# Top-2 mixture-of-experts feed-forward, attention, then a second mixture-of-experts feed-forward

A Trainium2 kernel in raw Bass, and a series of changes to it. Each change is traced through the code, then its result is given.

The kernel keeps the tokens in `X`, normalises and routes them in `NB` blocks of 512, and scatters each token's two weighted copies into per-expert rows of `pairs`. `experts` then streams `NT` tiles of 128 rows through eight `XS` and `YO` slots: sync loads, the tensor engine turns and multiplies, scalar and vector engines finish each stage, and Pool scatters the result rows. An attention block and a second routing follow, then `experts` runs again with its counts offset by `NT`. `rolled` writes the edge steps of a loop out, where it has any, and puts the rest in a `Fori`, while `At` gives each step its index, slot and number of earlier uses. Semaphores counted per block or tile order the engines, and each phase is its own `nc.Block()`.

## The inputs

The reference program's inputs, by name, type and shape:

~~~text
L0_attn_batch: float32 [16, 512, 128]
L0_attn_Wq: float32 [128, 128]
L0_attn_bq: float32 [128]
L0_attn_Wk: float32 [128, 128]
L0_attn_bk: float32 [128]
L0_attn_Wv: float32 [128, 128]
L0_attn_bv: float32 [128]
L0_attn_Wo: float32 [128, 128]
L0_attn_bo: float32 [128]
L0_ffn_router_DE: float32 [128, 8]
L0_ffn_w_in_shared_FD: float32 [256, 128]
L0_ffn_w_out_shared_DF: float32 [128, 256]
L0_ffn_w_swiglu_FD: float32 [256, 128]
L0_ffn_w_in_eDF: float32 [8, 128, 256]
L0_ffn_w_swiglu_eDF: float32 [8, 128, 256]
L0_ffn_w_out_eFD: float32 [8, 256, 128]
~~~

## The kernel

This version passes the check below. Parts that the changes do not touch are left out, as marked.

~~~python
from contextlib import ExitStack
import concourse.bass as bass
from concourse import mybir
F32 = mybir.dt.float32
F32R = mybir.dt.float32r
BF16 = mybir.dt.bfloat16
I32 = mybir.dt.int32
U32 = mybir.dt.uint32
ACT = mybir.ActivationFunctionType
ALU = mybir.AluOpType
AXX = mybir.AxisListType.X
P = 128
BT = 4
TOPK = 2
EPS = 1e-5
ds = bass.ds
class Steps:
    def __init__(self, eng, sem, n=0):
        self.eng, self.sem, self.base, self.n, self.last = eng, sem, 0, n, None
    def did(self, ins):
        ins.then_inc(self.sem, 1)
        self.n += 1
        self.last = None
        return ins
    def signals(self, ins, sem, count):
        ins.then_inc(sem, 1)
        self.last = sem, count
    def mark(self):
        return self.last or (self.sem, self.base + self.n)
    def settle(self):
        self.eng.wait_ge(*self.mark())
    def enter(self, turn, per_turn):
        self.before = self.base + self.n
        self.base, self.n = self.before + turn * per_turn, 0
    def leave(self, turns, per_turn):
        assert self.n == per_turn, f"steps in a turn of the loop: {self.n}, not {per_turn}"
        self.base, self.n = self.before + turns * per_turn, 0
class At:
    def __init__(self, i, buf, uses, total):
        self.i, self.buf, self.uses = i, buf, uses
        self.live = not isinstance(i, int) or 0 <= i < total
def rolled(eng, total, ahead, behind, body, steps=None, per_turn=0, n=2, peel=0):
    first = -(-max(behind, peel) // n) * n
    turns = (total - ahead - first) // n
    def peeled(i):
        body(lambda k: At(i + k, (i + k) % n, (i + k) // n, total))
    for i in range(-ahead, first):
        peeled(i)
    with eng.Fori(0, turns) as r:
        if steps:
            steps.enter(r, per_turn)
        for u in range(n):
            body(lambda k: At(first + r * n + (u + k), (first + u + k) % n, r + (first + u + k) // n, total))
        if steps:
            steps.leave(turns, per_turn)
    for i in range(first + turns * n, total + behind):
        peeled(i)
def wait(eng, sem, value):
    if not isinstance(value, int) or value > 0:
        eng.wait_ge(sem, value)
def macaron(nc, batch, wq, bq, wk, bk, wv, bv, wo, bo, router, w_in_sh, w_out_sh, w_sw_sh,
            w_in_e, w_sw_e, w_out_e, out):
    B, S, D = batch.shape
    E, _, F = w_in_e.shape
    N = B * S
    T = N // P
    NB = T // BT
    W = BT * P
    G = S // P
    FC = F // P
    assert D == P and S == W and FC == 2 and E == 8
    CAP = N + P
    SLOTS = 8
    NT = -(-(TOPK * T + E - 1) // SLOTS) * SLOTS
    DUMMY = 8
    assert NT - TOPK * T <= DUMMY
    ROW = D + 1
    PADS = TOPK * N
    SCALE = float(D) ** -0.5
    x_t = batch.rearrange("b (j p) d -> p (b j) d", p=P)
    out_t = out.rearrange("b (j p) d -> p (b j) d", p=P)
    pairs = nc.dram_tensor("pairs", [E * CAP + DUMMY * P, ROW], F32).ap()
    results = nc.dram_tensor("results", [PADS + (E + DUMMY) * P, D], F32).ap()
    results_t = results[0:PADS, :].rearrange("(k t p) d -> p k t d", k=TOPK, p=P)
    with ExitStack() as ctx:
        def sb(name, shape, dt=F32):
            return ctx.enter_context(nc.sbuf_tensor(name, shape, dt))
        def sem(name):
            return ctx.enter_context(nc.semaphore(name))
        def sems(name, n):
            return [sem(f"{name}{i}") for i in range(n)]
        bank = [ctx.enter_context(nc.psum_tensor(f"bank{i}", [P, 512], F32)) for i in range(8)]
        X = sb("X", [P, T, D])
        XTR = sb("XTR", [P, N])
        XTH = sb("XTH", [P, 2, W], F32R)
        XTL = sb("XTL", [P, 2, W], F32R)
        WEH = sb("WEH", [P, E * 2 * F], F32R)
        WEL = sb("WEL", [P, E * 2 * F], F32R)
        WOE = sb("WOE", [P, E * FC * D])
        SHH = sb("SHH", [P, 2 * F], F32R)
        SHL = sb("SHL", [P, 2 * F], F32R)
        WOS = sb("WOS", [P, FC, D])
        WT4 = sb("WT4", [P, 4, D])
        RT = sb("RT", [P, E])
# ... lines 105 to 129 left out
        XN = sb("XN", [P, 2, BT, D])
        XT32 = sb("XT32", [P, 2, W])
        ST = sb("ST", [P, 2, BT, 6])
        MV = sb("MV", [P, 2, BT, 2])
        MEAN = sb("MEAN", [P, T])
        VAR = sb("VAR", [P, T])
        STD = sb("STD", [P, T])
        SD = sb("SD", [P, 2, BT])
        RST = sb("RST", [P, 2, BT])
        RSTD = sb("RSTD", [P, T])
        SC = sb("SC", [P, BT, E])
        TOP = sb("TOP", [P, 2, BT, 8])
        TOPI = sb("TOPI", [P, BT, 8], U32)
        TNH = sb("TNH", [P, 2, BT, TOPK])
        GATE = sb("GATE", [P, 2, BT, TOPK])
        HOT = sb("HOT", [P, BT, TOPK, E])
        HOTB = sb("HOTB", [P, BT, E], BF16)
        RANK = sb("RANK", [P, BT, E])
        PICK = sb("PICK", [P, BT, TOPK, E])
        POS = sb("POS", [P, 2, BT, TOPK], U32)
        PAY = sb("PAY", [P, 2, TOPK, BT, ROW])
# ... lines 151 to 160 left out
        XS = view(0, SLOTS, ROW)
        YO = view(SLOTS * ROW, SLOTS, D)
        SSG = view(0, FC, W)
        SHH_T = view(FC * W, FC, W)
        AN = view(0, BT, D)
        AXT = view(512, W)
        QT = view(1024, W)
        KT = view(1536, W)
        PT = view(2048, 2, W)
        OT = view(3072, W)
        SHT = view(2048, 2 * F)
        XSH = sb("XSH", [P, 2, P], F32R)
        XSL = sb("XSL", [P, 2, P], F32R)
        SG = sb("SG", [P, 2, F])
        H = sb("H", [P, 2, F])
        HT = sb("HT", [P, 2, F])
        Y2 = sb("Y2", [P, 2, TOPK, BT, D])
        big = sb("big", [P, 2, BT, W])
        V = sb("V", [P, 2, G, D])
        NM = sb("NM", [P, 2, BT, G])
        SUM = sb("SUM", [P, 2, BT, G])
# ... lines 182 to 201 left out
        stored = sems("stored", 2)
        def wait_apart(eng, *waits):
            for s, v in waits:
                wait(eng, s, v)
            eng.memset(spare_v[:, :], 0.0)
        def pool_apart(pool, which, n, *waits):
            for s, v in waits:
                wait(pool, s, v)
            wait(pool, k[which], n)
            word = spare_p[:, 0:1] if which == "carried_s" else spare_p[:, 1:2]
            pool.tensor_tensor(word, spare_p[:, 2:3], spare_p[:, 2:3], ALU.add).then_inc(k[which], 1)
        def x_block(b):
            return X[:, ds(BT * b.i, BT), :] if not isinstance(b.i, int) else X[:, BT * b.i:BT * b.i + BT, :]
        def cut(buf, at, size):
            return buf[:, at:at + size] if isinstance(at, int) else buf[:, ds(at, size)]
# ... lines 217 to 220 left out
        def chunk(ap, j):
            return ap[:, j * P:(j + 1) * P]
# ... lines 223 to 227 left out
        with nc.Block() as block:
            @block.sync
            def _(sp):
                st3 = stage.rearrange("p (e g f) -> p e g f", e=E, g=2)
                sp.dma_start(st3[:, :, 0, :], w_in_e.rearrange("e d f -> d e f")).then_inc(k["weights_loaded"], 16)
                sp.dma_start(st3[:, :, 1, :], w_sw_e.rearrange("e d f -> d e f")).then_inc(k["weights_loaded"], 16)
                sp.dma_start(WOE[:, :].rearrange("p (e c d) -> p e c d", e=E, c=FC),
                             w_out_e.rearrange("e (c p) d -> p e c d", p=P)).then_inc(k["weights_loaded"], 16)
                sp.wait_ge(k["consts"], 1)
                sp.dma_start(pairs[E * CAP:E * CAP + DUMMY * P, :].rearrange("(e p) r -> p e r", p=P),
                             pad_rows[:, :, :]).then_inc(k["pads_written"], 16)
                sp.wait_ge(k["weights_loaded"], 48)
                sp.wait_ge(k["pads_written"], 16)
            @block.scalar
            def _(act):
                small = k["small_loaded"]
                act.dma_start(wst[:, 0:2, :],
                              w_in_sh.rearrange("(c p) d -> p c d", p=P)).then_inc(small, 16)
                act.dma_start(wst[:, 2:4, :], w_sw_sh.rearrange("(c p) d -> p c d", p=P)).then_inc(small, 16)
                act.dma_start(wst[:, 4:6, :].rearrange("p c d -> p (c d)"), w_out_sh).then_inc(small, 16)
                for n, w in enumerate((wq, wk, wv, wo)):
                    act.dma_start(XN[:, 0, n, :], w).then_inc(small, 16)
                act.dma_start(RT[:, :], router).then_inc(small, 16)
                act.dma_start(bq_s[:, :], bq.rearrange("(d a) -> d a", a=1)).then_inc(small, 16)
                act.dma_start(bk_s[:, :], bk.rearrange("(d a) -> d a", a=1)).then_inc(small, 16)
                act.dma_start(bias_row[:, 0, :], bv.rearrange("(a d) -> a d", a=1)).then_inc(small, 16)
                act.dma_start(bias_row[:, 1, :], bo.rearrange("(a d) -> a d", a=1)).then_inc(small, 16)
                act.wait_ge(small, 12 * 16)
                act.activation(bq_s[:, :], bq_s[:, :], ACT.Copy, scale=SCALE).then_inc(act_s, 1)
            @block.gpsimd
            def _(pool):
                st = Steps(pool, pool_s)
                for m, v in ((ident, 0.0), (before, 1.0), (ones, 1.0), (one_row, 1.0), (eps_c, EPS), (spare_p, 0.0), (pad_rows, 0.0),
                             (upto, 1.0)):
                    st.did(pool.memset(m[tuple(slice(None) for _ in m.shape)], v))
                st.did(pool.iota(ints[:, 0:E], pattern=[[P, E]], base=PADS + E * P, channel_multiplier=1))
                st.settle()
                st.did(pool.affine_select(out=ident[:, :], in_=ident[:, :], compare_op=ALU.not_equal, fill=1.0,
                                          base=0, pattern=[[-1, P]], channel_multiplier=1))
                st.did(pool.affine_select(out=before[:, :], in_=before[:, :], compare_op=ALU.is_gt, fill=0.0,
                                          base=0, pattern=[[1, P]], channel_multiplier=-1))
                st.did(pool.affine_select(out=upto[:, :, :], in_=upto[:, :, :], compare_op=ALU.is_ge, fill=0.0,
                                          base=0, pattern=[[1, E], [-1, E]], channel_multiplier=0))
                pool.tensor_copy(pad_rows[:, :, D:D + 1].bitcast(I32), ints[:, 0:E].unsqueeze(2)).then_inc(k["consts"], 1)
                st.did(pool.iota(dest[:, :, :], pattern=[[N, TOPK], [P, T]], base=0, channel_multiplier=1))
                st.did(pool.iota(tile_i[:, :], pattern=[[1, NT]], base=0, channel_multiplier=0))
                st.did(pool.iota(ints[:, E:2 * E], pattern=[[1, E]], base=0, channel_multiplier=0))
                st.settle()
                st.did(pool.tensor_copy(tile_no[:, :], tile_i[:, :]))
                st.did(pool.tensor_copy(expert_no[:, :], ints[:, E:2 * E]))
                pool.wait_ge(k["consts"], 1)
                st.settle()
                st.did(pool.iota(ints[:, 0:E], pattern=[[CAP, E]], base=0, channel_multiplier=0))
                st.settle()
                st.did(pool.tensor_copy(region[:, :], ints[:, 0:E]))
                st.did(pool.tensor_copy(next_row[:, :], ints[:, 0:E]))
                st.settle()
                st.did(pool.iota(ints[:, 0:1], pattern=[[0, 1]], base=0, channel_multiplier=1))
                st.settle()
                st.did(pool.tensor_copy(part_no[:, :], ints[:, 0:1]))
                st.settle()
                pool.wait_ge(k["pads_written"], 16)
                st.did(pool.iota(ints[:, 0:E], pattern=[[P, E]], base=PADS, channel_multiplier=1))
                st.settle()
                st.did(pool.tensor_copy(pad_rows[:, :, D:D + 1].bitcast(I32), ints[:, 0:E].unsqueeze(2)))
                st.settle()
            @block.tensor
            def _(pe):
                pe.wait_ge(k["small_loaded"], 12 * 16)
                pe.wait_ge(pool_s, 12)
                for c in range(4):
                    pe.transpose(chunk(bank[0], c), wst[:, c, :], ident[:, :])
                for n in range(4):
                    pe.transpose(chunk(bank[1], n), XN[:, 0, n, :], ident[:, :])
                for c in range(FC):
                    mm = pe.transpose(chunk(bank[2], c), wst[:, 4 + c, :], ident[:, :])
                mm.then_inc(k["prep_transposed"], 1)
            @block.vector
            def _(dve):
                st = Steps(dve, vec)
                dve.wait_ge(k["prep_transposed"], 1)
                st.did(dve.tensor_copy(SHT, bank[0][:, :]))
                st.did(dve.tensor_copy(WT4[:, :, :].rearrange("p n d -> p (n d)"), bank[1][:, :]))
                st.did(dve.tensor_copy(WOS[:, :, :].rearrange("p n d -> p (n d)"), bank[2][:, 0:F]))
                st.settle()
                st.did(dve.tensor_copy(SHH[:, :], SHT))
                dve.wait_ge(k["weights_loaded"], 48)
                st.did(dve.tensor_copy(WEH[:, :], stage))
                st.settle()
                st.did(dve.tensor_tensor(SHL[:, :], SHT, SHH[:, :].bitcast(F32), ALU.subtract))
                st.did(dve.tensor_tensor(WEL[:, :], stage, WEH[:, :].bitcast(F32), ALU.subtract))
                st.settle()
                vec_at.append(st.n)
# ... lines 321 to 360 left out
        def act_payload(act, b, done):
# ... lines 362 to 364 left out
            for j in range(BT):
                ins = act.activation(PAY[:, b.buf, 1, j, 0:D], XN[:, b.buf, j, :], ACT.Copy,
                                     scale=GATE[:, b.buf, j, 1:2])
            ins.then_inc(k["pay1"], 1)
        def dve_norm(dve, st, b, done):
            n = done + b.i
            wait(dve, k["xt_turned"], n - 1)
            wait(dve, k["pay1"], n - 1)
            for j in range(BT):
                t = BT * b.i + j
# ... lines 375 to 394 left out
        def dve_top(dve, st, b, done):
# ... lines 396 to 399 left out
            for j in range(BT):
                ins = dve.max(TOP[:, b.buf, j, :], SC[:, j, :])
            st.signals(ins, k["topped"], n + 1)
            wait_apart(dve, st.mark())
# ... lines 404 to 412 left out
        def dve_payload(dve, st, b, done):
# ... lines 414 to 416 left out
            st.signals(dve.tensor_scalar(GATE[:, b.buf, :, :], TNH[:, b.buf, :, :], 0.5, 0.5, ALU.mult, ALU.add), k["gate_done"], n + 1)
            where = dest[:, :, BT * b.i:BT * b.i + BT] if isinstance(b.i, int) else dest[:, :, ds(BT * b.i, BT)]
            st.did(dve.tensor_copy(PAY[:, b.buf, :, :, D:D + 1].bitcast(I32), where.unsqueeze(3)))
            st.settle()
            for j in range(BT):
                ins = dve.tensor_scalar(PAY[:, b.buf, 0, j, 0:D], XN[:, b.buf, j, :],
                                               GATE[:, b.buf, j, 0:1], None, ALU.mult)
            st.signals(ins, k["pay0"], n + 1)
        def dve_place(dve, st, b, done):
            wait(dve, k["ranked"], done + b.i + 1)
            st.did(dve.tensor_tensor(RANK[:, :, :], bank[1][:, 0:BT * E].rearrange("p (j e) -> p j e", e=E),
                                     next_row[:, :].unsqueeze(1).to_broadcast([P, BT, E]), ALU.add))
            st.settle()
            st.signals(dve.tensor_tensor(next_row[:, :], bank[1][:, BT * E:(BT + 1) * E], next_row[:, :], ALU.add), k["rank_read"], done + b.i + 1)
            st.did(dve.tensor_tensor(PICK[:, :, :, :], HOT[:, :, :, :],
                                     RANK[:, :, :].unsqueeze(2).to_broadcast([P, BT, TOPK, E]), ALU.mult))
            st.settle()
            with nc.allow_low_precision(reason="row numbers: whole, below 2^24"):
                st.signals(dve.tensor_reduce(POS[:, b.buf, :, :], PICK[:, :, :, :], AXX, ALU.add), k["placed"], done + b.i + 1)
        def pool_scatter(pool, b, done):
            n = done + b.i
            pool_apart(pool, "carried_s", n, (k["pay0"], n + 1), (k["pay1"], n + 1), (k["placed"], n + 1))
            for j in range(BT):
                for c in range(TOPK):
                    pool.indirect_dma_start(pairs, bass.IndirectOffsetOnAxis(ap=POS[:, b.buf, j, c:c + 1], axis=0),
                                            PAY[:, b.buf, c, j, :], None).then_inc(scattered[b.buf], 16)
        def pe_shared_up(pe, b, done):
            n = done + b.i
            wait(pe, k["xt_split" if done == 0 else "kept_split"], b.i + 1)
            hi, lo = XTH[:, b.buf, :], XTL[:, b.buf, :]
            for c in range(FC):
                wait(pe, k[f"hid{c}"], n)
                for g in range(2):
                    ps = bank[2 + 2 * c + g]
# ... lines 451 to 481 left out
        A_STATS = 2 * BT * 2
        with nc.Block() as block:
            @block.sync
            def _(sp):
                def load(at):
                    b = at(0)
                    wait(sp, x_loaded[b.buf], 16 * b.uses)
                    sp.dma_start(x_block(b), x_t[:, BT * b.i:BT * b.i + BT, :] if isinstance(b.i, int)
                                 else x_t[:, ds(BT * b.i, BT), :]).then_inc(x_loaded[b.buf], 16)
                rolled(sp, NB, 0, 0, load)
            @block.vector
            def _(dve):
                st = Steps(dve, vec, vec_at[0])
                def stats(at):
                    b = at(0)
                    wait_apart(dve, (x_loaded[b.buf], 16 * (b.uses + 1)))
                    for j in range(BT):
                        st.did(dve.bn_stats(ST[:, b.buf, j, :], tile_of(X, BT * b.i + j).rearrange("p a d -> p (a d)")))
                    wait_apart(dve, st.mark())
                    for j in range(BT):
                        ins = dve.bn_aggr(MV[:, 0, j, :], ST[:, b.buf, j, :])
                    st.did(ins)
                    st.settle()
                    for c, all_of in enumerate((MEAN, VAR)):
                        ins = dve.tensor_copy(cols(all_of, b), MV[:, 0, :, c])
                    st.signals(ins, k["stats_done"], b.i + 1)
                    st.settle()
                rolled(dve, NB, 0, 0, stats, st, 2 * (BT + 1))
                dve.wait_ge(k["std_done"], 1)
                st.did(dve.reciprocal(RSTD[:, :], STD[:, :]))
                st.settle()
                def body(at):
                    new, b = at(1), at(0)
                    if new.live:
                        dve_norm(dve, st, new, 0)
                    if b.live:
                        dve_shared_mul(dve, st, b, 0)
                    if new.live:
                        dve_split(dve, st, new, 0)
                        dve_top(dve, st, new, 0)
                    if b.live:
                        dve_shared_add(dve, st, b, 0)
                    if new.live:
                        dve_payload(dve, st, new, 0)
                        dve_place(dve, st, new, 0)
                rolled(dve, NB, 1, 0, body, st, 2 * (1 + 6 + 1 + 2))
                vec_at[0] = st.base + st.n
            @block.scalar
            def _(act):
                act.wait_ge(k["stats_done"], NB)
                act.activation(STD[:, :], VAR[:, :], ACT.Sqrt, bias=eps_c[:, :]).then_inc(k["std_done"], 1)
                def body(at):
                    new, b = at(1), at(0)
                    if new.live:
                        act_copy_xt(act, new, 0)
                    if b.live:
                        act_shared(act, b, 0)
                    if new.live:
                        act_gates(act, new, 0)
                        act_payload(act, new, 0)
                rolled(act, NB, 1, 0, body)
            @block.tensor
            def _(pe):
                def body(at):
                    new, b = at(1), at(0)
                    if new.live:
                        pe_route(pe, new, 0)
                    if b.live:
                        pe_shared_up(pe, b, 0)
                    if new.live:
                        pe_score(pe, new, 0)
                    if b.live:
                        pe_shared_down(pe, b, 0)
                    if new.live:
                        pe_rank(pe, new, 0)
                rolled(pe, NB, 1, 0, body)
            @block.gpsimd
            def _(pool):
                rolled(pool, NB, 0, 0, lambda at: pool_scatter(pool, at(0), 0))
                for s in scattered:
                    pool.wait_ge(s, BT * TOPK * 16 * NB // 2)
        def experts(done):
            first = done == 0
            ffn = 0 if first else 1
            with nc.Block() as block:
                @block.vector
                def _(dve):
                    st = Steps(dve, vec, vec_at[0])
                    st.did(dve.tensor_scalar(pad_at[:, :], next_row[:, :], part_no[:, :], None, ALU.add))
                    cnt, tiles, ends = tcnt[:, 0, :], tcnt[:, 1, :], tcnt[:, 2, :]
                    st.did(dve.tensor_tensor(cnt, next_row[0:1, :], region[0:1, :], ALU.subtract))
                    st.settle()
                    st.did(dve.tensor_scalar(tcnt_i[:, 0, :], cnt, float(P - 1), None, ALU.add))
                    st.settle()
                    st.did(dve.tensor_scalar(tcnt_i[:, 1, :], tcnt_i[:, 0, :], 7, None, ALU.arith_shift_right))
                    st.settle()
                    st.did(dve.tensor_copy(tiles, tcnt_i[:, 1, :]))
                    st.settle()
                    st.did(dve.tensor_tensor(tee[:, :, :], upto[:, :, :], tiles.unsqueeze(1).to_broadcast([1, E, E]), ALU.mult))
                    st.settle()
                    st.did(dve.tensor_reduce(ends, tee[:, :, :], AXX, ALU.add))
                    st.settle()
                    tbl = big[0:1, 0, :, :].rearrange("p a w -> p (a w)")[:, 0:NT * E].rearrange("p (t e) -> p t e", e=E)
                    st.did(dve.tensor_tensor(tbl, tile_no[:, :].unsqueeze(2).to_broadcast([1, NT, E]),
                                             ends.unsqueeze(1).to_broadcast([1, NT, E]), ALU.is_ge))
                    st.settle()
                    ex, gone, row = tot_t[:, 0, :], tot_t[:, 1, :], tot_t[:, 2, :]
                    st.did(dve.tensor_reduce(ex, tbl, AXX, ALU.add))
                    st.settle()
                    st.did(dve.tensor_tensor(tbl, tbl, tiles.unsqueeze(1).to_broadcast([1, NT, E]), ALU.mult))
                    st.settle()
                    st.did(dve.tensor_reduce(gone, tbl, AXX, ALU.add))
                    st.did(dve.tensor_scalar(expert_of[:, :], ex, float(E - 1), None, ALU.min))
                    st.settle()
                    st.did(dve.tensor_tensor(row, tile_no[:, :], gone, ALU.subtract))
                    st.did(dve.tensor_scalar(ex, ex, float(CAP), None, ALU.mult))
                    st.settle()
                    st.did(dve.scalar_tensor_tensor(out=row_of[:, :], in0=row, scalar=float(P), in1=ex,
                                                    op0=ALU.mult, op1=ALU.add))
                    st.signals(dve.tensor_copy(next_row[:, :], region[:, :]), k["table_done"], ffn + 1)
                    st.settle()
                    def body(at):
                        nx, t, od = at(1), at(0), at(-2)
                        if nx.live:
                            wait(dve, k["xs_high"], done + nx.i + 1)
                            wait(dve, k["e_up"], done + nx.i - 1)
                            st.signals(dve.tensor_tensor(XSL[:, nx.buf % 2, :], bank[nx.buf % 2][:, 0:P],
                                                     XSH[:, nx.buf % 2, :].bitcast(F32), ALU.subtract), k["xs_low"], done + nx.i + 1)
                        if t.live:
                            wait(dve, k["e_silu"], done + t.i + 1)
                            wait(dve, k["e_turned"], done + t.i - 1)
                            st.signals(dve.tensor_tensor(H[:, t.buf % 2, :], bank[2 + t.buf % 2][:, F:2 * F],
                                                     SG[:, t.buf % 2, :], ALU.mult), k["e_hid"], done + t.i + 1)
                        if od.live:
                            wait(dve, k["e_down"], done + od.i + 1)
                            wait(dve, y_sent[od.buf], 16 * (done // SLOTS + od.uses))
                            st.signals(dve.tensor_scalar(YO[:, od.buf, :], bank[6 + od.buf % 2][:, 0:D], 0.5, None,
                                                     ALU.mult), k["e_out"], done + od.i + 1)
                    rolled(dve, NT, 1, 2, body, st, 0, n=SLOTS)
                    vec_at[0] = st.base + st.n
                @block.gpsimd
                def _(pool):
                    pool.wait_ge(k["table_done"], ffn + 1)
                    for e in range(E):
                        pool.indirect_dma_start(pairs, bass.IndirectOffsetOnAxis(ap=pad_at[:, e:e + 1], axis=0),
                                                pad_rows[:, e, :], None).then_inc(k["stored_y"], 16)
                    def send(at):
                        t = at(0)
                        pool_apart(pool, "carried_y", done + t.i, (k["e_out"], done + t.i + 1))
                        pool.indirect_dma_start(
                            results, bass.IndirectOffsetOnAxis(ap=XS[:, t.buf, D:D + 1].bitcast(U32), axis=0),
                            YO[:, t.buf, :], None).then_inc(y_sent[t.buf], 16)
                    rolled(pool, NT, 0, 0, send, n=SLOTS)
                    for s in y_sent:
                        pool.wait_ge(s, 16 * (done + NT) // SLOTS)
                @block.sync
                def _(sp):
                    sp.wait_ge(k["table_done"], ffn + 1)
                    sp.wait_ge(k["stored_y"], 16 * E * (ffn + 1))
                    rows = [sp.alloc_register(f"row{ffn}_{i}") for i in range(SLOTS)]
                    with sp.Fori(0, NT // SLOTS) as r:
                        sp.reg_load(rows, row_of[0:1, ds(r * SLOTS, SLOTS)])
                        for u in range(SLOTS):
                            row = sp.snap(rows[u], min_val=0, max_val=E * CAP + (DUMMY - 1) * P)
                            wait(sp, y_sent[u], 16 * (done // SLOTS + r))
                            sp.dma_start(XS[:, u, :], pairs[ds(row, P), :]).then_inc(xs_loaded[u], 16)
                @block.scalar
                def _(act):
                    def body(at):
                        nx, t, ld = at(1), at(0), at(-1)
                        if nx.live:
                            wait(act, k["xs_turned"], done + nx.i + 1)
                            wait(act, k["e_up"], done + nx.i - 1)
                            act.activation(XSH[:, nx.buf % 2, :], bank[nx.buf % 2][:, 0:P], ACT.Copy)\
                               .then_inc(k["xs_high"], 1)
                        if t.live:
                            wait(act, k["e_up"], done + t.i + 1)
                            wait(act, k["e_hid"], done + t.i - 1)
                            act.activation(SG[:, t.buf % 2, :], bank[2 + t.buf % 2][:, 0:F], ACT.Silu)\
                               .then_inc(k["e_silu"], 1)
                        if ld.live:
                            wait(act, k["e_turned"], done + ld.i + 1)
                            wait(act, k["e_down"], done + ld.i - 1)
                            act.activation(HT[:, ld.buf % 2, :], bank[4 + ld.buf % 2][:, 0:F], ACT.Copy)\
                               .then_inc(k["e_copied"], 1)
                    rolled(act, NT, 1, 1, body, n=SLOTS)
                @block.tensor
                def _(pe):
                    pe.wait_ge(k["table_done"], ffn + 1)
                    up_regs = [pe.alloc_register(f"up{ffn}_{i}") for i in range(SLOTS)]
                    down_regs = [pe.alloc_register(f"down{ffn}_{i}") for i in range(SLOTS)]
                    def expert(reg):
                        return pe.snap(reg, min_val=0, max_val=E - 1)
                    def body(nx, t, ld, od, up_reg, down_reg):
                        if t.live:
                            e = expert(up_reg)
                            ps = bank[2 + t.buf % 2][:, :]
                            hi, lo = XSH[:, t.buf % 2, :], XSL[:, t.buf % 2, :]
                            wait(pe, k["xs_low"], done + t.i + 1)
                            wait(pe, k["e_hid"], done + t.i - 1)
                            pe.matmul(ps, lo, WEH[:, ds(e * 2 * F, 2 * F)], start=True, stop=False)
                            pe.matmul(ps, hi, WEL[:, ds(e * 2 * F, 2 * F)], start=False, stop=False)
                            pe.matmul(ps, hi, WEH[:, ds(e * 2 * F, 2 * F)], start=False, stop=True)\
                              .then_inc(k["e_up"], 1)
                        if od.live:
                            e = expert(down_reg)
                            wait(pe, k["e_copied"], done + od.i + 1)
                            wait(pe, k["e_out"], done + od.i - 1)
                            for c in range(FC):
                                mm = pe.matmul(bank[6 + od.buf % 2][:, 0:D], HT[:, od.buf % 2, c * P:(c + 1) * P],
                                               WOE[:, ds(e * FC * D + c * D, D)], start=(c == 0), stop=(c == FC - 1))
                            mm.then_inc(k["e_down"], 1)
                        if ld.live:
                            wait(pe, k["e_hid"], done + ld.i + 1)
                            wait(pe, k["e_copied"], done + ld.i - 1)
                            for c in range(FC):
                                mm = pe.transpose(chunk(bank[4 + ld.buf % 2], c), H[:, ld.buf % 2, c * P:(c + 1) * P],
                                                  ident[:, :])
                            mm.then_inc(k["e_turned"], 1)
                        if nx.live:
                            wait(pe, xs_loaded[nx.buf], 16 * (done // SLOTS + nx.uses + 1))
                            wait(pe, k["xs_low"], done + nx.i - 1)
                            pe.transpose(bank[nx.buf % 2][:, 0:P], XS[:, nx.buf, 0:D], ident[:, :])\
                              .then_inc(k["xs_turned"], 1)
                    def some(lo, hi):
                        ups = range(max(lo, 0), min(hi, NT))
                        downs = range(max(lo - 2, 0), min(hi - 2, NT))
                        if len(ups):
                            pe.reg_load(up_regs[:len(ups)], expert_of[0:1, ups[0]:ups[-1] + 1])
                        if len(downs):
                            pe.reg_load(down_regs[:len(downs)], expert_of[0:1, downs[0]:downs[-1] + 1])
                        for i in range(lo, hi):
                            def at(d):
                                return At(i + d, (i + d) % SLOTS, (i + d) // SLOTS, NT)
                            body(at(1), at(0), at(-1), at(-2), up_regs[max(i - max(lo, 0), 0)],
                                 down_regs[max(i - 2 - max(lo - 2, 0), 0)])
                    turns = (NT - 4) // SLOTS
                    some(-1, 3)
                    with pe.Fori(0, turns) as r:
                        pe.reg_load(up_regs, expert_of[0:1, ds(r * SLOTS + 3, SLOTS)])
                        pe.reg_load(down_regs, expert_of[0:1, ds(r * SLOTS + 1, SLOTS)])
                        for u in range(SLOTS):
                            def at(d):
                                return At(r * SLOTS + (3 + u + d), (3 + u + d) % SLOTS, r + (3 + u + d) // SLOTS, NT)
                            body(at(1), at(0), at(-1), at(-2), up_regs[u], down_regs[u])
                    some(3 + turns * SLOTS, NT)
                    some(NT, NT + 2)
        experts(0)
        def dve_combine(dve, st, b, done):
            dve.wait_ge(y_loaded[b.buf], 16 * (done // 2 + b.uses + 1))
            st.did(dve.tensor_tensor(x_block(b), x_block(b), Y2[:, b.buf, 0, :, :], ALU.add))
            st.settle()
            st.signals(dve.tensor_tensor(x_block(b), x_block(b), Y2[:, b.buf, 1, :, :], ALU.add), k["combined"], done + b.i + 1)
        def dve_stats(dve, st, b, which, done_sem):
            wait_apart(dve, st.mark())
            for j in range(BT):
                st.did(dve.bn_stats(ST[:, which, j, :], tile_of(X, BT * b.i + j).rearrange("p a d -> p (a d)")))
            wait_apart(dve, st.mark())
            for j in range(BT):
                ins = dve.bn_aggr(MV[:, which, j, :], ST[:, which, j, :])
            st.signals(ins, done_sem, b.i + 1)
        def load_y(sp, b, done):
            wait(sp, k["combined"], done + b.i - 1)
            src = results_t[:, :, BT * b.i:BT * b.i + BT, :] if isinstance(b.i, int) else results_t[:, :, ds(BT * b.i, BT), :]
            for c in range(TOPK):
                sp.dma_start(Y2[:, b.buf, c, :, :], src[:, c, :, :]).then_inc(y_loaded[b.buf], 8 * 2)
        with nc.Block() as block:
            @block.sync
            def _(sp):
                rolled(sp, NB, 0, 0, lambda at: load_y(sp, at(0), 0), peel=1)
            @block.vector
            def _(dve):
                st = Steps(dve, vec, vec_at[0])
                def body(at):
                    new, b, old = at(1), at(0), at(-1)
                    if new.live:
                        dve.wait_ge(y_loaded[new.buf], 32 * (new.uses + 1))
                        st.settle()
                        st.did(dve.tensor_tensor(x_block(new), x_block(new), Y2[:, new.buf, 0, :, :], ALU.add))
                        st.settle()
                        st.signals(dve.tensor_tensor(x_block(new), x_block(new), Y2[:, new.buf, 1, :, :], ALU.add), k["combined"], new.i + 1)
                        dve_stats(dve, st, new, 0, k["a_stats"])
# ... lines 764 to 783 left out
                    if b.live:
                        for a in range(BT):
# ... lines 786 to 788 left out
                            st.signals(dve.tensor_reduce(NM[:, b.buf, a, :],
                                                     bank[4 + a % 2][:, :].rearrange("p (g c) -> p g c", c=P),
                                                     AXX, ALU.max, negate=True), k["m_ready"], BT * b.i + (a + 1))
                    if new.live:
                        wait(dve, k["k_made"], new.i + 1)
                        wait(dve, k["s_made"], BT * new.i)
                        st.signals(dve.tensor_scalar(KT, bank[3][:, :], bk_s[:, :], None, ALU.add), k["k_ready"], new.i + 1)
                    if old.live:
                        dve_keep(dve, st, old, NB)
# ... lines 798 to 800 left out
                    if b.live:
# ... lines 802 to 808 left out
                        st.settle()
                        st.did(dve.tensor_scalar(R3[:, :, :], R3[:, :, :], 1e-6, None, ALU.add))
                        st.settle()
                        st.did(dve.reciprocal(R4[:, :, :], R3[:, :, :]))
# ... lines 813 to 830 left out
            def _(act):
                def body(at):
                    new, b, old = at(1), at(0), at(-1)
                    if new.live:
# ... lines 835 to 877 left out
            def _(pe):
                def body(at):
                    new, b, old = at(1), at(0), at(-1)
                    if b.live:
# ... lines 882 to 887 left out
                    if new.live:
                        wait(pe, k["a_normed"], new.i + 1)
                        if isinstance(new.i, int):
                            wait(pe, k["xt_copied"], NB + max(new.i - 2, 0))
                        else:
                            wait(pe, k["xt_copied"], NB + new.i - 2)
# ... lines 894 to 942 left out
            def _(pool):
                rolled(pool, NB, 0, 0, lambda at: pool_scatter(pool, at(0), NB))
                for s in scattered:
                    pool.wait_ge(s, BT * TOPK * 16 * NB)
        experts(NT)
        with nc.Block() as block:
            @block.sync
            def _(sp):
                rolled(sp, NB, 0, 0, lambda at: load_y(sp, at(0), NB))
            @block.tensor
            def _(pe):
                def body(at):
                    new, b = at(1), at(0)
                    if new.live:
                        pe_shared_up(pe, new, NB)
                    if b.live:
                        pe_shared_down(pe, b, NB)
                rolled(pe, NB, 1, 0, body)
            @block.scalar
            def _(act):
                def body(at):
                    new, b = at(1), at(0)
                    if new.live:
                        act_shared(act, new, NB)
                    if b.live:
                        wait(act, k["combined"], NB + b.i + 1)
                        act.dma_start(out_t[:, BT * b.i:BT * b.i + BT, :] if isinstance(b.i, int)
                                      else out_t[:, ds(BT * b.i, BT), :], x_block(b)).then_inc(stored[b.buf], 16)
                        wait(act, stored[b.buf], 16 * (b.uses + 1))
                rolled(act, NB, 1, 0, body)
            @block.vector
            def _(dve):
                st = Steps(dve, vec, vec_at[0])
                def body(at):
                    new, b, nxt = at(1), at(0), at(2)
                    if nxt.live:
                        dve_split_kept(dve, st, nxt)
                    if new.live:
                        dve_shared_mul(dve, st, new, NB)
                    if b.live:
                        dve_shared_add(dve, st, b, NB)
                        dve.wait_ge(y_loaded[b.buf], 32 * (NB // 2 + b.uses + 1))
                        st.settle()
                        st.did(dve.tensor_tensor(x_block(b), x_block(b), Y2[:, b.buf, 0, :, :], ALU.add))
                        st.settle()
                        st.signals(dve.tensor_tensor(x_block(b), x_block(b), Y2[:, b.buf, 1, :, :], ALU.add), k["combined"], NB + b.i + 1)
                rolled(dve, NB, 2, 0, body, st, 2 * 2)
_INS = ["L0_attn_batch", "L0_attn_Wq", "L0_attn_bq", "L0_attn_Wk", "L0_attn_bk", "L0_attn_Wv", "L0_attn_bv",
        "L0_attn_Wo", "L0_attn_bo", "L0_ffn_router_DE", "L0_ffn_w_in_shared_FD", "L0_ffn_w_out_shared_DF",
        "L0_ffn_w_swiglu_FD", "L0_ffn_w_in_eDF", "L0_ffn_w_swiglu_eDF", "L0_ffn_w_out_eFD"]
def kernel(**inputs):
# ... lines 994 to 998 left out
    for name in _INS:
        a = np.ascontiguousarray(inputs[name])
        arrays[name] = a
        args.append(nc.dram_tensor(name, a.shape, mybir.dt.from_np(a.dtype), kind="ExternalInput").ap())
    shape = arrays["L0_attn_batch"].shape
    args.append(nc.dram_tensor("out", shape, F32, kind="ExternalOutput").ap())
# ... lines 1005 to 1008 left out
~~~

## The check

Each version is built for the chip and then run in the instruction-level simulator with its race detector on. The run must end, and the outputs must be finite and agree with the reference within bounds. A version can fail by a data race (a PSUM bank conflict among them), a semaphore race, a deadlock, NaN or inf, wrong values, a read of memory that it has not written, or a refusal by the build. The simulator fills memory that was never written with NaN and refuses most reads of bytes that still belong to an earlier tile.

## Change 1, to the kernel above

This one passes the check and is taken as given; a later change starts from it.

~~~diff
--- before.py
+++ after.py
@@ -39,8 +39,8 @@
     def __init__(self, i, buf, uses, total):
         self.i, self.buf, self.uses = i, buf, uses
         self.live = not isinstance(i, int) or 0 <= i < total
-def rolled(eng, total, ahead, behind, body, steps=None, per_turn=0, n=2, peel=0):
-    first = -(-max(behind, peel) // n) * n
+def rolled(eng, total, ahead, behind, body, steps=None, per_turn=0, n=2, peel=2):
+    first = -(-(behind + peel) // n) * n
     turns = (total - ahead - first) // n
     def peeled(i):
         body(lambda k: At(i + k, (i + k) % n, (i + k) // n, total))
@@ -617,7 +617,7 @@
                             wait(dve, y_sent[od.buf], 16 * (done // SLOTS + od.uses))
                             st.signals(dve.tensor_scalar(YO[:, od.buf, :], bank[6 + od.buf % 2][:, 0:D], 0.5, None,
                                                      ALU.mult), k["e_out"], done + od.i + 1)
-                    rolled(dve, NT, 1, 2, body, st, 0, n=SLOTS)
+                    rolled(dve, NT, 1, 2, body, st, 0, n=SLOTS, peel=SLOTS)
                     vec_at[0] = st.base + st.n
                 @block.gpsimd
                 def _(pool):
@@ -639,12 +639,15 @@
                     sp.wait_ge(k["table_done"], ffn + 1)
                     sp.wait_ge(k["stored_y"], 16 * E * (ffn + 1))
                     rows = [sp.alloc_register(f"row{ffn}_{i}") for i in range(SLOTS)]
-                    with sp.Fori(0, NT // SLOTS) as r:
+                    def load(r):
                         sp.reg_load(rows, row_of[0:1, ds(r * SLOTS, SLOTS)])
                         for u in range(SLOTS):
                             row = sp.snap(rows[u], min_val=0, max_val=E * CAP + (DUMMY - 1) * P)
-                            wait(sp, y_sent[u], 16 * (done // SLOTS + r))
+                            wait(sp, y_sent[u], (r + done // SLOTS) * 16)
                             sp.dma_start(XS[:, u, :], pairs[ds(row, P), :]).then_inc(xs_loaded[u], 16)
+                    load(0)
+                    with sp.Fori(1, NT // SLOTS) as r:
+                        load(r)
                 @block.scalar
                 def _(act):
                     def body(at):
@@ -748,7 +751,7 @@
         with nc.Block() as block:
             @block.sync
             def _(sp):
-                rolled(sp, NB, 0, 0, lambda at: load_y(sp, at(0), 0), peel=1)
+                rolled(sp, NB, 0, 0, lambda at: load_y(sp, at(0), 0))
             @block.vector
             def _(dve):
                 st = Steps(dve, vec, vec_at[0])
~~~

## Change 2, on top of change 1

~~~diff
--- before.py
+++ after.py
@@ -718,16 +718,16 @@
                                 return At(i + d, (i + d) % SLOTS, (i + d) // SLOTS, NT)
                             body(at(1), at(0), at(-1), at(-2), up_regs[max(i - max(lo, 0), 0)],
                                  down_regs[max(i - 2 - max(lo - 2, 0), 0)])
-                    turns = (NT - 4) // SLOTS
-                    some(-1, 3)
+                    turns = (NT - 5) // SLOTS
+                    some(-1, 4)
                     with pe.Fori(0, turns) as r:
-                        pe.reg_load(up_regs, expert_of[0:1, ds(r * SLOTS + 3, SLOTS)])
-                        pe.reg_load(down_regs, expert_of[0:1, ds(r * SLOTS + 1, SLOTS)])
+                        pe.reg_load(up_regs, expert_of[0:1, ds(r * SLOTS + 4, SLOTS)])
+                        pe.reg_load(down_regs, expert_of[0:1, ds(r * SLOTS + 2, SLOTS)])
                         for u in range(SLOTS):
                             def at(d):
-                                return At(r * SLOTS + (3 + u + d), (3 + u + d) % SLOTS, r + (3 + u + d) // SLOTS, NT)
+                                return At(r * SLOTS + (4 + u + d), (4 + u + d) % SLOTS, r + (4 + u + d) // SLOTS, NT)
                             body(at(1), at(0), at(-1), at(-2), up_regs[u], down_regs[u])
-                    some(3 + turns * SLOTS, NT)
+                    some(4 + turns * SLOTS, NT)
                     some(NT, NT + 2)
         experts(0)
         def dve_combine(dve, st, b, done):
~~~

The change starts the tensor engine's `Fori` in `experts` at tile 4 instead of 3 and moves its register loads, `At` indices and tail accordingly. Two things are to be checked: whether `up_regs` and `down_regs` hold the experts of `t` and `od` in every step, and whether `some(-1, 4)`, the `turns` of the loop and the tail together visit each tile once with matching `buf` and `uses`.

`T` is 4·`NB`, so `TOPK * T` is 8·`NB` and `NT` rounds 8·`NB` + 7 up to 8·`NB` + 8. `some(-1, 4)` loads up experts 0 to 3 and down experts 0 and 1. Step i takes `up_regs[i]` for i from 0 to 3, and `down_regs[i - 2]` at i = 2 and 3; before that `od` is negative and not live. In the loop `t` is 8r + 4 + u and `od` is 8r + 2 + u, and the slices start at 8r + 4 and 8r + 2, indexed by u. The tail loads four of each, indexed by i minus its start, and `some(NT, NT + 2)` loads the last two down experts. Every register holds its tile's expert.

`turns` is (8·`NB` + 3) // 8 = `NB`. The steps are -1 to 3, 4 to 8·`NB` + 3, 8·`NB` + 4 to `NT` - 1, then `NT` and `NT` + 1: each once.

`At` receives (4 + u + d) % 8 and r + (4 + u + d) // 8, with 4 + u + d between 2 and 12. These equal i % 8 and i // 8, so `xs_loaded[nx.buf]` is awaited at 16 per use of the slot.

Verdict: it passes the check.

Result: the version passed the check.

## Change 3, on top of change 2

~~~diff
--- before.py
+++ after.py
@@ -617,7 +617,7 @@
                             wait(dve, y_sent[od.buf], 16 * (done // SLOTS + od.uses))
                             st.signals(dve.tensor_scalar(YO[:, od.buf, :], bank[6 + od.buf % 2][:, 0:D], 0.5, None,
                                                      ALU.mult), k["e_out"], done + od.i + 1)
-                    rolled(dve, NT, 1, 2, body, st, 0, n=SLOTS, peel=SLOTS)
+                    rolled(dve, NT, 1, 2, body, st, 0, n=SLOTS)
                     vec_at[0] = st.base + st.n
                 @block.gpsimd
                 def _(pool):
@@ -639,15 +639,12 @@
                     sp.wait_ge(k["table_done"], ffn + 1)
                     sp.wait_ge(k["stored_y"], 16 * E * (ffn + 1))
                     rows = [sp.alloc_register(f"row{ffn}_{i}") for i in range(SLOTS)]
-                    def load(r):
+                    with sp.Fori(0, NT // SLOTS) as r:
                         sp.reg_load(rows, row_of[0:1, ds(r * SLOTS, SLOTS)])
                         for u in range(SLOTS):
                             row = sp.snap(rows[u], min_val=0, max_val=E * CAP + (DUMMY - 1) * P)
-                            wait(sp, y_sent[u], (r + done // SLOTS) * 16)
+                            wait(sp, y_sent[u], 16 * (done // SLOTS + r))
                             sp.dma_start(XS[:, u, :], pairs[ds(row, P), :]).then_inc(xs_loaded[u], 16)
-                    load(0)
-                    with sp.Fori(1, NT // SLOTS) as r:
-                        load(r)
                 @block.scalar
                 def _(act):
                     def body(at):
@@ -751,7 +748,7 @@
         with nc.Block() as block:
             @block.sync
             def _(sp):
-                rolled(sp, NB, 0, 0, lambda at: load_y(sp, at(0), 0))
+                rolled(sp, NB, 0, 0, lambda at: load_y(sp, at(0), 0), peel=1)
             @block.vector
             def _(dve):
                 st = Steps(dve, vec, vec_at[0])
~~~

The change drops the `SLOTS` peel from the vector loop of `experts`, folds the first `XS` load turn back into a `Fori` from 0, and gives `load_y` `peel=1`. Two things are to be checked: whether the `y_sent` wait with a register count is right on every turn, the first included, and whether the `combined` count awaited in `load_y` is never negative inside the rolled loop.

In the `Fori` from 0, `r` is a register, so `wait` always emits `wait_ge`. In the first `experts` call turn 0 awaits 0, which holds at once. Turn r awaits 16·r, one `y_sent[u]` increment of 16 per earlier tile of slot u, so `XS` is reloaded only after that tile's `send`. In the second call `done // SLOTS` adds `NT` / 8 uses, all awaited by Pool before the first call ended. The vector loop takes the default peel: `first` is 8, the smallest `od` in its `Fori` is tile 6 with slot 6 and uses 0, and `turns` is (`NT` - 9) // 8 = `NB` - 1, with the tail running on from 8·`NB`.

`load_y` with `peel=1` gives `first` = -(-1 // 2) * 2 = 2. Steps 0 and 1 are integers and ask for -1 and 0, which `wait` drops. The `Fori` starts at block 2, so `done + b.i - 1` is at least 1. That count means blocks up to b - 2 have been combined, so the earlier user of `Y2[:, b.buf]` is finished.

Verdict: it passes the check.

Result: the version passed the check.

## Change 4, to the kernel above

~~~diff
--- before.py
+++ after.py
@@ -294,7 +294,7 @@
             @block.tensor
             def _(pe):
                 pe.wait_ge(k["small_loaded"], 12 * 16)
-                pe.wait_ge(pool_s, 12)
+                pe.wait_ge(pool_s, 9)
                 for c in range(4):
                     pe.transpose(chunk(bank[0], c), wst[:, c, :], ident[:, :])
                 for n in range(4):
~~~

The change lowers the `pool_s` count that the tensor engine awaits before its preparatory transposes from 12 to 9. Two things are to be checked: whether `pool_s` can reach 9 only after the `affine_select` that writes `ident` has completed, and whether the remaining `small_loaded` wait, together with that count, orders every transpose after all writes to the `ident`, `wst` and `XN` bytes it reads.

Pool's first loop has eight `memset` entries, each under `st.did`, and the `iota` after it is the ninth. `st.settle()` then makes Pool itself wait for `pool_s` at 9. Only after that comes the `affine_select` with `out=ident[:, :]`, the tenth increment, followed by those for `before` and `upto`, the eleventh and twelfth.

So `pe.wait_ge(pool_s, 9)` is satisfied by the same count that lets Pool begin the write of the diagonal. When the tensor engine passes it, `ident` is sure to hold only the 0.0 of its memset, and the `affine_select` may still be ahead or under way. The first `pe.transpose` reads `ident[:, :]` with nothing ordering it after that write.

The other wait is 12 * 16 on `small_loaded`: three DMAs into `wst`, four into `XN`, and five for the router and biases, each adding 16. It covers the loaded weights but carries no count from Pool. The read of `ident` therefore races with its write, and on a chip too the transposes could multiply by zeros.

Verdict: it fails with a data race.

Result: the version failed with a data race.

~~~text
RaceCondition: Single-core race (core 0)
READ(ident) without proper synchronization with prior op WRITE(ident) which is Pool instruction #15, but this READ is only synchronized with Pool instructions through #14.
Prior Instruction I-87 :  PL TensorScalarAffineSelect out=[dt.float32@ident_set:[[128, 128], [1, 128]]] in=[R[Pool_val_1065353216_88], dt.float32@ident_set:[[128, 128], [1, 128]]] base=0 pattern=[[-1, 128]] channel_multiplier=1 compare_op=AluOpType.not_equal fill_value=nan  update:S[pool_steps]++1
Current Instruction I-119 :  PE Matmult wait:S[pool_steps]>=9 out=[dt.float32@bank0_set:[[512, 128], [1, 128]]] in=[dt.float32@ident_set:[[128, 128], [1, 128]], dt.float32@arena_set:[[3584, 128], [1, 128]]] start_tensor_calc=True stop_tensor_calc=True is_transpose=True tile_size=(128, 128) tile_position=(0, 0) 
~~~

## Change 5, to the kernel above

~~~diff
--- before.py
+++ after.py
@@ -715,16 +715,16 @@
                                 return At(i + d, (i + d) % SLOTS, (i + d) // SLOTS, NT)
                             body(at(1), at(0), at(-1), at(-2), up_regs[max(i - max(lo, 0), 0)],
                                  down_regs[max(i - 2 - max(lo - 2, 0), 0)])
-                    turns = (NT - 4) // SLOTS
-                    some(-1, 3)
+                    turns = (NT - 5) // SLOTS
+                    some(-1, 4)
                     with pe.Fori(0, turns) as r:
-                        pe.reg_load(up_regs, expert_of[0:1, ds(r * SLOTS + 3, SLOTS)])
-                        pe.reg_load(down_regs, expert_of[0:1, ds(r * SLOTS + 1, SLOTS)])
+                        pe.reg_load(up_regs, expert_of[0:1, ds(r * SLOTS + 4, SLOTS)])
+                        pe.reg_load(down_regs, expert_of[0:1, ds(r * SLOTS + 2, SLOTS)])
                         for u in range(SLOTS):
                             def at(d):
-                                return At(r * SLOTS + (3 + u + d), (3 + u + d) % SLOTS, r + (3 + u + d) // SLOTS, NT)
+                                return At(r * SLOTS + (4 + u + d), (4 + u + d) % SLOTS, r + (4 + u + d) // SLOTS, NT)
                             body(at(1), at(0), at(-1), at(-2), up_regs[u], down_regs[u])
-                    some(3 + turns * SLOTS, NT)
+                    some(4 + turns * SLOTS, NT)
                     some(NT, NT + 2)
         experts(0)
         def dve_combine(dve, st, b, done):
~~~

The change moves one tile from the tail of the tensor engine's `experts` loop to its head, so the `Fori` begins at tile 4 with shifted register loads. Two things are to be checked: whether the head, the recomputed `turns` and the tail cover every tile up to `NT + 1` exactly once, and whether the `expert_of` slices at offsets 4 and 2 match the tiles `t` and `od` that use them.

`NB` is `T // BT` with `BT` 4, so `TOPK * T` is 8·`NB` and `NT` is 8·`NB` + 8. The head `some(-1, 4)` runs steps -1, 0, 1, 2 and 3. `(NT - 5) // SLOTS` is (8·`NB` + 3) // 8, which is `NB`, so the `Fori` runs steps 4 to 8·`NB` + 3. `some(4 + turns * SLOTS, NT)` runs the four steps up to `NT` - 1, and `some(NT, NT + 2)` drains the last two. No step is missed or repeated. A register index counts as live always, and rightly: in the loop `od` is at least 2 and `nx` at most 8·`NB` + 4, below `NT`.

At turn r and position u, `at(0)` is 8r + 4 + u, and `up_regs[u]` was loaded from `r * SLOTS + 4` plus u. `at(-2)` is 8r + 2 + u, and `down_regs[u]` came from `r * SLOTS + 2` plus u. In the head, `downs` is 0 and 1, used at steps 2 and 3 as indices 0 and 1. The tail indexes its registers from the first tile it loads. `At` is given (4 + u + d) % 8 and r + (4 + u + d) // 8, which are the slot and uses of its index. Each matmul therefore slices `WEH`, `WEL` or `WOE` at its own tile's expert.

Verdict: it passes the check.

Result: the version passed the check.
